# Context transposes for batches 1 to 3 moved from TensorE and ScalarE to DMA transposes on the SP queue

A Trainium2 kernel in raw Bass, reviewed for correctness before it was run.

## The reference

~~~python
import numpy as np
import jax
import jax.numpy as jnp
def _softmax(x, axis=-1):
    return jax.nn.softmax(x, axis=axis)
def _gelu(x):
    return jax.nn.gelu(x, approximate=True)
def _silu(x):
    return jax.nn.silu(x)
def _sigmoid(x):
    return jax.nn.sigmoid(x)
def _layernorm(x, axis=-1, eps=1e-05):
    m = jnp.mean(x, axis=axis, keepdims=True)
    v = jnp.var(x, axis=axis, keepdims=True)
    return (x - m) / jnp.sqrt(v + eps)
def _scatter_add(tgt, idx, src, axis=0):
    return tgt.at[idx].add(src)
def _segment_sum(src, seg, n):
    return jax.ops.segment_sum(src, seg, n)
kernel_name = 'mk_xattn_ffn_d1_seqx_r4_e16d03'
def setup_inputs(seed: int=0):
    np.random.seed(seed)
    _w = jnp.asarray
    def _rec_inputs():
        import jax
        import jax.numpy as jnp
        _rk = jax.random.key(seed)
        x = -7.109e-05 + 0.9999 * jax.random.normal(jax.random.fold_in(_rk, 1), (4, 512, 512), jnp.float32)
        _lenS = 512 - jax.random.randint(jax.random.fold_in(_rk, 7), (4,), 0, max(1, 512 // 4) + 1, jnp.int32)
        _lenS2 = 512 - jax.random.randint(jax.random.fold_in(_rk, 8), (4,), 0, max(1, 512 // 4) + 1, jnp.int32)
        _ctx_2048P = jax.random.normal(jax.random.fold_in(_rk, 11), (4, 16, 512), jnp.float32)
        _ctx_2048c = jax.random.dirichlet(jax.random.fold_in(_rk, 511), 0.3 * jnp.ones((16,), jnp.float32), (4, 512))
        _ctx_2048t = jnp.einsum('bsk,bkd->bsd', _ctx_2048c, _ctx_2048P)
        _ctx_2048t = _ctx_2048t * jax.lax.rsqrt(jnp.mean(jnp.square(_ctx_2048t)) + 1e-12) * 0.953939
        ctx_2048 = -3.05549e-07 + 0.0199987 * (_ctx_2048t + 0.3 * jax.random.normal(jax.random.fold_in(_rk, 611), (4, 512, 512), jnp.float32))
        return (x, ctx_2048)
    x, ctx_2048 = _rec_inputs()
    def _L0_xattn_setup():
        import jax, jax.numpy as jnp
        import numpy as np
        FP8_MAX = 448.0
        ACT_EPS = 0.0001
        W_EPS = 1e-06
        BLK = 128
        def quant_dequant_act_1x128(x):
            E, M, K = x.shape
            xb = x.reshape(E, M, K // BLK, BLK)
            amax = jnp.max(jnp.abs(xb), axis=-1, keepdims=True)
            safe = jnp.maximum(amax, ACT_EPS)
            q = (xb * (FP8_MAX / safe)).astype(jnp.float8_e4m3fn)
            return (q.astype(jnp.float32) * (safe / FP8_MAX)).reshape(E, M, K)
        def quant_dequant_weight_128x128(w):
            E, N, K = w.shape
            wb = w.reshape(E, N // BLK, BLK, K // BLK, BLK)
            amax = jnp.max(jnp.abs(wb), axis=(2, 4), keepdims=True)
            safe = jnp.maximum(amax, W_EPS)
            q = (wb * (FP8_MAX / safe)).astype(jnp.float8_e4m3fn)
            return (q.astype(jnp.float32) * (safe / FP8_MAX)).reshape(E, N, K)
        key = jax.random.key(seed)
        kx, kw = jax.random.split(key)
        E, M, K, N = (8, 1024, 512, 512)
        x = jax.random.normal(kx, (E, M, K), dtype=jnp.float32)
        weight = jax.random.normal(kw, (E, N, K), dtype=jnp.float32) * 0.02
        return {'x': x, 'weight': weight}
    _L0_xattn_all = _L0_xattn_setup()
    _L0_xattn_in = {k: v for k, v in _L0_xattn_all.items() if k in ()}
    del _L0_xattn_all
    def _L0_ffn_setup():
        import jax, jax.numpy as jnp
        import numpy as np
        H = 512
        I = 256
        K = 8
        E = 128
        TOPK = 4
        EPS = 1e-08
        key = jax.random.key(seed)
        ks = jax.random.split(key, 10)
        s = 0.02
        return {'x': jax.random.normal(ks[0], (4, 512, H), jnp.float32), 'w_router': jax.random.normal(ks[1], (H, E), jnp.float32) * s, 'w_gate': jax.random.normal(ks[2], (H, K * I), jnp.float32) * s, 'w_up': jax.random.normal(ks[3], (H, K * I), jnp.float32) * s, 'w_down': jax.random.normal(ks[4], (I, H), jnp.float32) * s, 'amplitudes': jax.random.normal(ks[5], (E, K, 2), jnp.float32) * 0.1, 'expert_scale': jnp.ones((E,), jnp.float32), 'shared_w_gate': jax.random.normal(ks[6], (H, 2 * I), jnp.float32) * s, 'shared_w_up': jax.random.normal(ks[7], (H, 2 * I), jnp.float32) * s, 'shared_w_down': jax.random.normal(ks[8], (2 * I, H), jnp.float32) * s}
    _L0_ffn_all = _L0_ffn_setup()
    _L0_ffn_in = {k: v for k, v in _L0_ffn_all.items() if k in ('w_router', 'w_gate', 'w_up', 'w_down', 'amplitudes', 'expert_scale', 'shared_w_gate', 'shared_w_up', 'shared_w_down')}
    del _L0_ffn_all
    return {'x': x, 'ctx_2048': ctx_2048, 'L0_ffn_w_router': _L0_ffn_in['w_router'], 'L0_ffn_w_gate': _L0_ffn_in['w_gate'], 'L0_ffn_w_up': _L0_ffn_in['w_up'], 'L0_ffn_w_down': _L0_ffn_in['w_down'], 'L0_ffn_amplitudes': _L0_ffn_in['amplitudes'], 'L0_ffn_expert_scale': _L0_ffn_in['expert_scale'], 'L0_ffn_shared_w_gate': _L0_ffn_in['shared_w_gate'], 'L0_ffn_shared_w_up': _L0_ffn_in['shared_w_up'], 'L0_ffn_shared_w_down': _L0_ffn_in['shared_w_down']}
def reference(x, ctx_2048, L0_ffn_w_router, L0_ffn_w_gate, L0_ffn_w_up, L0_ffn_w_down, L0_ffn_amplitudes, L0_ffn_expert_scale, L0_ffn_shared_w_gate, L0_ffn_shared_w_up, L0_ffn_shared_w_down):
    import jax
    import jax.numpy as jnp
    def _L0_xattn_ref(x, weight):
        import jax, jax.numpy as jnp
        import numpy as np
        FP8_MAX = 448.0
        ACT_EPS = 0.0001
        W_EPS = 1e-06
        BLK = 128
        def quant_dequant_act_1x128(x):
            E, M, K = x.shape
            xb = x.reshape(E, M, K // BLK, BLK)
            amax = jnp.max(jnp.abs(xb), axis=-1, keepdims=True)
            safe = jnp.maximum(amax, ACT_EPS)
            q = (xb * (FP8_MAX / safe)).astype(jnp.float8_e4m3fn)
            return (q.astype(jnp.float32) * (safe / FP8_MAX)).reshape(E, M, K)
        def quant_dequant_weight_128x128(w):
            E, N, K = w.shape
            wb = w.reshape(E, N // BLK, BLK, K // BLK, BLK)
            amax = jnp.max(jnp.abs(wb), axis=(2, 4), keepdims=True)
            safe = jnp.maximum(amax, W_EPS)
            q = (wb * (FP8_MAX / safe)).astype(jnp.float8_e4m3fn)
            return (q.astype(jnp.float32) * (safe / FP8_MAX)).reshape(E, N, K)
        xq = quant_dequant_act_1x128(x)
        wq = quant_dequant_weight_128x128(weight)
        return jnp.einsum('emk,enk->emn', xq, wq)
    def _L0_ffn_ref(x, w_router, w_gate, w_up, w_down, amplitudes, expert_scale, shared_w_gate, shared_w_up, shared_w_down):
        import jax, jax.numpy as jnp
        import numpy as np
        H = 512
        I = 256
        K = 8
        E = 128
        TOPK = 4
        EPS = 1e-08
        B, S, _ = x.shape
        T = B * S
        xt = x.reshape(T, H)
        probs = jax.nn.softmax(xt @ w_router, axis=-1)
        topk_p, topk_idx = jax.lax.top_k(probs, TOPK)
        topk_w = topk_p / (jnp.sum(topk_p, axis=-1, keepdims=True) + EPS)
        gate = (xt @ w_gate).reshape(T, K, I)
        up = (xt @ w_up).reshape(T, K, I)
        basis = jax.nn.silu(gate) * up
        p = amplitudes[..., 0] ** 2 + amplitudes[..., 1] ** 2
        mix = p / (jnp.sum(p, axis=-1, keepdims=True) + EPS)
        mix_sel = mix[topk_idx]
        mixed = jnp.einsum('tek,tki->tei', mix_sel, basis)
        down = jnp.einsum('tei,ih->teh', mixed, w_down)
        coeff = topk_w * expert_scale[topk_idx]
        out = jnp.einsum('teh,te->th', down, coeff)
        shared = jax.nn.silu(xt @ shared_w_gate) * (xt @ shared_w_up) @ shared_w_down
        out = out + shared
        return out.reshape(B, S, H)
    x = x + _L0_xattn_ref(_layernorm(x, axis=-1), ctx_2048)
    x = x + _L0_ffn_ref(_layernorm(x, axis=-1), L0_ffn_w_router, L0_ffn_w_gate, L0_ffn_w_up, L0_ffn_w_down, L0_ffn_amplitudes, L0_ffn_expert_scale, L0_ffn_shared_w_gate, L0_ffn_shared_w_up, L0_ffn_shared_w_down)
    return x
_drawn_inputs = setup_inputs
def setup_inputs(seed=0):
    import zlib
    import numpy as np
    out = dict(_drawn_inputs(seed))
    spreads = {'L0_ffn_expert_scale': (1.0, 0.6)}
    factors = {'L0_ffn_w_router': 8.0,
     'L0_ffn_w_gate': 4.639,
     'L0_ffn_w_up': 4.542,
     'L0_ffn_w_down': 4.53,
     'L0_ffn_amplitudes': 8.0,
     'L0_ffn_shared_w_gate': 2.759,
     'L0_ffn_shared_w_up': 2.702,
     'L0_ffn_shared_w_down': 2.705}
    for name, (base, spread) in spreads.items():
        noise = np.random.default_rng([zlib.crc32(name.encode()), seed]).standard_normal(out[name].shape)
        drawn = base * np.exp(spread * noise) if base else spread * noise
        out[name] = jnp.asarray(drawn.astype(out[name].dtype))
    for name, factor in factors.items():
        out[name] = (out[name] * factor).astype(out[name].dtype)
    return out
~~~

## The kernel before

This version passed the check below.

Parts that the change does not touch are left out, as marked.

~~~python
from contextlib import ExitStack
import concourse.bass as bass
from concourse import mybir
ALU = mybir.AluOpType
ACT = mybir.ActivationFunctionType
AX = mybir.AxisListType
F32 = mybir.dt.float32
F16 = mybir.dt.float16
BF16 = mybir.dt.bfloat16
U32 = mybir.dt.uint32
I32 = mybir.dt.int32
ABSMAX = bass.bass_isa.ReduceOp.absmax
P = 128
EXPONENT = 0x7F800000
FP8_MAX = 448.0
FP8_TINY = 2.0 ** -6
ROUND = 1.5 * 2.0 ** 20
ACT_EPS = 1e-4
W_EPS = 1e-6
LN_EPS = 1e-5
TOP_EPS = 1e-8
LN_GAIN = 2.0 ** 10
TO_2_14 = 2.0 ** -14
SMALLEST = 1e-30
# ... lines 25 to 39 left out
def build(nc, x, ctx, w_router, w_gate, w_up, w_down, amplitudes, expert_scale,
          s_gate, s_up, s_down, out):
    B, S, D = x.shape
    E = w_router.shape[1]
    I = w_down.shape[0]
    K = w_gate.shape[1] // I
    TOPK = 4
    KC = D // P
    NB = S // P
    TILES = B * NB
    CW = 512
    KPC = CW // I
    PAIRS = K // KPC
    IS = s_gate.shape[1]
    HW = I + IS
    HC = HW // P
    CHUNKS = 2 + 2 * (PAIRS + 1)
    DOWN = CHUNKS - 1
    GROUPS = [(0, 3)] + [(n, min(n + 2, CHUNKS)) for n in range(3, CHUNKS, 2)]
    assert IS == CW and D == CW and E == P and NB == 4 and KPC == 2 and KC == 4
    SLOT = {1: 0, 2: 1, 3: 2, 4: 3, 5: 5, 6: 6, 7: 4, 8: 0, 9: 1, 10: 2, DOWN: 3}
    ORDER = list(range(DOWN)) + [DOWN]
    LENT = {9: 5, 10: 6}
# ... lines 63 to 69 left out
    with ExitStack() as stack:
        def sb(name, shape, dt=F32):
            return stack.enter_context(nc.sbuf_tensor(name, shape, dt))
        def sem(name):
            return stack.enter_context(nc.semaphore(name))
# ... lines 75 to 166 left out
        def bank(name):
            return stack.enter_context(nc.psum_tensor(name, [P, 512], F32))
# ... lines 169 to 173 left out
        SIDE = HW // 2
# ... lines 175 to 180 left out
        consts = sem("consts")
        passed_dve = sem("passed_dve")
        mix_step = sem("mix_step")
        lane_flipped, lane_spread = sem("lane_flipped"), sem("lane_spread")
        w_summed, w_lane, w_hi_done, w_ready = sem("w_summed"), sem("w_lane"), sem("w_hi_done"), sem("w_ready")
        up_back_done = sem("up_back_done")
        ctx_maxed, ctx_lane = sem("ctx_maxed"), sem("ctx_lane")
        ctx_scaled_dve, ctx_scaled_act, ctx_scaled_pool = sem("ctx_scaled_dve"), sem("ctx_scaled_act"), sem("ctx_scaled_pool")
        ctx_mask, ctx_round_dve, ctx_round_pool = sem("ctx_mask"), sem("ctx_round_dve"), sem("ctx_round_pool")
        turned0, kept0, turned1, kept1 = sem("turned0"), sem("kept0"), sem("turned1"), sem("kept1")
        hT_in = [sem("hT_hi_in"), sem("hT_lo_in")]
        xT_in = sem("xT_in")
        zT_in = [sem("zT_hi_in"), sem("zT_lo_in")]
        y_done, y2_done = sem("y_done"), sem("y2_done")
        shared_abs = sem("shared_abs")
        stat_step, rstd_done = sem("stat_step"), sem("rstd_done")
        xq_step, x_round = sem("xq_step"), sem("x_round")
        att_full, att_step = sem("att_full"), sem("att_step")
        ln_step, rstd2_done = sem("ln_step"), sem("rstd2_done")
        z_hi_done, z_lo_done = sem("z_hi_done"), sem("z_lo_done")
        logit_full, top_step, exp_done = sem("logit_full"), sem("top_step"), sem("exp_done")
        weight_turned, weightT_kept = sem("weight_turned"), sem("weightT_kept")
        coef_full, coef_done = sem("coef_full"), sem("coef_done")
        gate_full, up_full, silu_done = sem("gate_full"), sem("up_full"), sem("silu_done")
        up_read, mix_acc = sem("up_read"), sem("mix_acc")
# ... lines 206 to 209 left out
        CTX_LANE, CTX_MASKS, CTX_ROUNDS = 4, 2, 2
        STAT_STEPS, RSTD_STEPS, XQ_STEPS, X_ROUNDS, ATT_STEPS, LN_STEPS = 4, 2, 7, 2, 16, 4
        TOP_STEPS, HID_STEPS, W_LANE, MIX_STEPS, MIX_ACC = 10, 6, 6, 6, 2 * PAIRS - 1
        HI, LO = 0, 1
        def lanes():
            out = [("ctx", 0)] + [("w", g) for g in range(len(GROUPS))]
            return out + [("ctx", b) for b in range(1, B)]
        LANES = lanes()
        def ctx_turns(t):
            j, b = t % NB, t // NB
            c = (b + 1) * NB
            if b + 1 >= B:
                return [], []
            if j == 1 and b > 0:
                return [], [c, c + 1]
            if j == 2:
                return ([], [c + 2, c + 3]) if b > 0 else ([c, c + 1], [c + 2, c + 3])
            return [], []
        def ctx_lanes_in(t):
            return t % NB == 0 and t > 0 and t // NB + 1 < B
        def uses0():
            out = [("ctx", c) for c in range(NB)] + [("z", 0), ("weight", 0), ("coef", 0), ("z", 1), ("weight", 1)]
            for t in range(1, TILES):
                front = t + 1 < TILES
                early, late = ctx_turns(t)
                if t % NB == 2 and t > 2:
                    early, late = late[:1], late[1:]
                out += [("coef", t)] + [("ctx", c) for c in early]
                out += [("ctx", c) for c in late] + [("weight", t + 1)] * front
            return out
        def uses1():
            def lane(what, i):
                return [("flip_" + what, i), ("spread_" + what, i)]
            out = lane("ctx", 0) + lane("w", 0) + [("x", 0)] + lane("w", 1) + [("x", 1)]
            out += lane("w", 2) + lane("w", 3) + [("z", 1)] + lane("w", 4) + lane("w", 5)
            for t in range(1, TILES):
                front, first = t + 1 < TILES, lane("ctx", 1) if t == 1 else []
                out += [("x", 2)] * (t == 1) + first
                if ctx_lanes_in(t):
                    out += lane("ctx", t // NB + 1)
            return out
        USES = [uses0(), uses1()]
        TURNS = [[use for use in uses if use[0] in ("ctx", "x", "z")] for uses in USES]
        def turn_of(bank, kind, i):
            return TURNS[bank].index((kind, i))
        def use(t, p):
# ... lines 256 to 258 left out
        def w_part(h, n):
            if n == 0:
                return wr[h][:].rearrange("p c w -> p (c w)")
            if n == DOWN:
                return wd[h][:].rearrange("p c w -> p (c w)")
            return wgu[:, n - 1, h].rearrange("p c w -> p (c w)")
        def w_staged(n):
            width = KC * E if n == 0 else HC * D if n == DOWN else KC * CW
            return y_out[:, 1, :] if n == 0 else stage[SLOT[n]][:, 0:width]
        def wait_scale(eng, n):
            group = [first <= n < end for first, end in GROUPS].index(True)
# ... lines 270 to 272 left out
        def wait_staged(eng, n):
            if n == 0:
                eng.wait_ge(router_in, 16)
            else:
                eng.wait_ge(stage_in[SLOT[n]], 16 * slot_uses(n) + (16 if n == DOWN else 0))
        def wait_first_tile(eng, n):
            p = (n - 1) // 2 - 1
            eng.wait_ge((gate_full, up_full)[(n - 1) % 2], use(0, p) + 1)
        def wait_ctx_rounded(eng, c):
            if c in (2, 3):
                eng.wait_ge(ctx_round_dve, CTX_ROUNDS * (c - 1))
            else:
                eng.wait_ge(ctx_round_pool, CTX_ROUNDS * (c + 1 if c < 2 else c - 1))
        def wait_z_turned(eng, t, h):
            if t >= 2:
                eng.wait_ge(zT_in[h], 16 * (t - 1))
            else:
                eng.wait_ge((turned0, turned1)[h], turn_of(h, "z", t) + 1)
        block = stack.enter_context(nc.Block())
        @block.sync
        def _(sp):
# ... lines 294 to 302 left out
            def load_chunk(n):
# ... lines 304 to 307 left out
                if slot_before(n):
                    wait_ready(sp, slot_before(n))
                    wait_first_tile(sp, slot_before(n))
                elif SLOT[n] == 4:
                    for c in (1, 3):
                        wait_ctx_rounded(sp, c)
                slot = stage[SLOT[n]]
                def put(dst0, src):
                    kc = src.shape[0] // P
                    w = src.shape[1]
                    sp.dma_start(slot[:, dst0:dst0 + kc * w].rearrange("p (c w) -> p c w", c=kc),
                                 src.rearrange("(c p) w -> p c w", p=P)).then_inc(stage_in[SLOT[n]], 16)
                if n == DOWN:
                    put(0, w_down)
                    put(I // P * D, s_down)
                else:
                    src = (s_gate, s_up) if n <= 2 else (w_gate, w_up)
                    col = 0 if n <= 2 else (n - 3) // 2 * CW
                    put(0, src[(n - 1) % 2][:, col:col + CW])
            def turn_h(s):
                wait_at(sp, down_full, s)
                sp.wait_ge(h_hi_done, s + 1)
                sp.dma_start_transpose(hT[HI][:], hs[HI][:]).then_inc(hT_in[HI], 16)
                sp.wait_ge(hid_step, HID_STEPS * (s + 1))
                sp.dma_start_transpose(hT[LO][:], hs[LO][:]).then_inc(hT_in[LO], 16)
            def turn_z(t):
                sp.wait_ge(up_full, use(t - 2, PAIRS - 1) + 1)
                sp.wait_ge(z_hi_done, t)
                sp.dma_start_transpose(zT[HI][:, t % 2], z[HI][:]).then_inc(zT_in[HI], 16)
                sp.wait_ge(z_lo_done, t)
                sp.dma_start_transpose(zT[LO][:, t % 2], z[LO][:]).then_inc(zT_in[LO], 16)
            def turn_x(t):
                sp.wait_ge(att_full, KC * t)
                sp.wait_ge(x_round, X_ROUNDS * (t + 1))
                sp.dma_start_transpose(x_qT[:], x_q[:]).then_inc(xT_in, 16)
            def store(s):
                sp.wait_ge(down_read, s + 1)
                sp.dma_start(out_t[s * P:(s + 1) * P, :], y_out[:, s % 2, :]).then_inc(stored[s % 2], 16)
            load_ctx(0, 0)
            load_x(0)
            for k in range(1, NB):
                load_ctx(0, k)
            load_chunk(0)
            load_chunk(1)
            sp.dma_start(amp[:], amplitudes).then_inc(small_in, 16)
            sp.dma_start(escale[:], expert_scale.rearrange("(e o) -> e o", o=1)).then_inc(small_in, 16)
            load_chunk(2)
            load_x(1)
            for n in (3, 4, 5, 6):
                load_chunk(n)
            load_x(2)
            for n in (7, 8, 9, 10, DOWN):
                load_chunk(n)
            wait_ready(sp, 7)
            wait_first_tile(sp, 7)
            for t in range(TILES):
                j, b = t % NB, t // NB
                if j == 0 and b + 1 < B:
                    for k in range(NB):
                        load_ctx(b + 1, k)
                if 3 <= t + 2 < TILES:
                    load_x(t + 2)
                if t >= 1:
                    turn_h(t - 1)
                if t == 2:
                    store(0)
                if t >= 2:
                    store(t - 1)
                if 2 <= t + 1 < TILES:
                    turn_z(t + 1)
                if 3 <= t + 2 < TILES:
                    turn_x(t + 2)
            turn_h(TILES - 1)
            store(TILES - 1)
            sp.wait_ge(stored[0], 16 * (TILES // 2))
            sp.wait_ge(stored[1], 16 * (TILES // 2))
        @block.gpsimd
        def _(pool):
            nc.gpsimd.memset(minus_half[:], -0.5).then_inc(made, 1)
            nc.gpsimd.iota(iota_i[:], [[1, P]], base=0, channel_multiplier=0).then_inc(made, 1)
            nc.gpsimd.memset(ones[:], 1.0).then_inc(made, 1)
            nc.gpsimd.memset(ident32[:], 0.0).then_inc(made, 1)
            pool.wait_ge(made, 4)
            nc.gpsimd.affine_select(out=ident32[:], in_=ident32[:], compare_op=ALU.not_equal, fill=1.0,
                                    base=0, pattern=[[-1, P]], channel_multiplier=1).then_inc(made, 1)
            nc.gpsimd.tensor_tensor(rstd[:], ones[:, 0:1], minus_half[:], ALU.pow).then_inc(made, 1)
            def scale_ctx(c):
                pool.wait_ge(ctx_lane, CTX_LANE * (c // NB + 1))
                k = c % NB
                c4 = lambda a: a.rearrange("p (c n) -> p c n", c=KC)
                nc.gpsimd.tensor_tensor(c4(ctx_in[:, k]), c4(ctx_in[:, k]),
                                        ctx_mul[:, k].unsqueeze(2).to_broadcast([P, KC, P]), ALU.mult
                                        ).then_inc(ctx_scaled_pool, 1)
            def round_ctx(c):
                k = c % NB
                ch = Chain(pool, ctx_round_pool, CTX_ROUNDS, c if c < 2 else c - 2)
                pool.wait_ge(ctx_mask, CTX_MASKS * (c + 1))
                ch.did(nc.gpsimd.tensor_tensor(ctx_in[:, k], ctx_in[:, k], ctx_m[:, k % 2], ALU.add))
                ch.sync()
                if c >= 2:
                    pool.wait_ge(turned0, turn_of(HI, "ctx", c - 2) + 1)
                ch.did(nc.gpsimd.tensor_tensor(ctx_q[:, k % 2], ctx_in[:, k], ctx_m[:, k % 2], ALU.subtract))
                ch.end()
            def rstd_of(t):
                pool.wait_ge(stat_step, STAT_STEPS * (t + 1))
                nc.gpsimd.tensor_tensor(rstd[:], var[:], minus_half[:], ALU.pow).then_inc(rstd_done, 1)
            def round_x(t):
                ch = Chain(pool, x_round, X_ROUNDS, t)
                pool.wait_ge(xq_step, XQ_STEPS * (t + 1))
                ch.did(nc.gpsimd.tensor_tensor(x_v[:], x_v[:], x_m[:], ALU.add))
                ch.sync()
                if t >= 1:
                    if t >= 4:
                        pool.wait_ge(xT_in, 16 * (t - 3))
                    else:
                        pool.wait_ge(turned1, turn_of(LO, "x", t - 1) + 1)
                ch.did(nc.gpsimd.tensor_tensor(x_q[:], x_v[:], x_m[:], ALU.subtract))
                ch.end()
            def rstd2_of(t):
                ch = Chain(pool, rstd2_done, RSTD_STEPS, t)
                pool.wait_ge(ln_step, LN_STEPS * t + 4)
                ch.did(nc.gpsimd.tensor_tensor(gain2[:], var2[:], minus_half[:], ALU.pow))
                ch.sync()
                ch.did(nc.gpsimd.tensor_tensor(shift2[:], neg_mean2[:], gain2[:], ALU.mult))
                ch.end()
            def mix_parts(t, p):
                pool.wait_ge(up_read, use(t, p) + 1)
                mixed = hid[:, t % 2, 0:I]
                one, two = part[:, p % 2, 0:I], part[:, p % 2, I:CW]
                done = MIX_ACC * t + max(2 * p - 1, 0)
                if p == 0:
                    wait_at(pool, hid_step, HID_STEPS * (t - 1))
                    nc.gpsimd.tensor_tensor(mixed, one, two, ALU.add).then_inc(mix_acc, 1)
                    return
                pool.wait_ge(mix_acc, done)
                nc.gpsimd.tensor_tensor(mixed, mixed, one, ALU.add).then_inc(mix_acc, 1)
                pool.wait_ge(mix_acc, done + 1)
                nc.gpsimd.tensor_tensor(mixed, mixed, two, ALU.add).then_inc(mix_acc, 1)
            pool.wait_ge(made, 6)
            rstd_of(0)
            round_ctx(0)
# ... lines 449 to 459 left out
            for t in range(1, TILES):
# ... lines 461 to 477 left out
                for c in late[:1]:
                    if t % NB == 1 or b == 0:
                        round_ctx(c)
                for c in late[1:]:
                    round_ctx(c)
                mix_parts(t, 1)
# ... lines 484 to 488 left out
        def _(act):
            def sum_w(n):
                wait_staged(act, n)
                if n in LENT:
                    wait_ready(act, LENT[n])
                    wait_first_tile(act, LENT[n])
                nc.scalar.activation(w_part(0, n).bitcast(BF16), w_staged(n), ACT.Abs,
                                     accum_out=w_max[:, n:n + 1]).then_inc(w_summed, 1)
            def scale_ctx(c):
                k = c % NB
                act.wait_ge(ctx_lane, CTX_LANE * (c // NB + 1))
                for kc in range(KC):
                    part_k = ctx_in[:, k, kc * P:(kc + 1) * P]
                    ins = nc.scalar.activation(part_k, part_k, ACT.Copy, scale=ctx_mul[:, k, kc:kc + 1])
                ins.then_inc(ctx_scaled_act, 1)
            def split_w(n):
                wait_scale(act, n)
                nc.scalar.activation(w_part(0, n), w_staged(n), ACT.Copy, scale=w_scale[:, n:n + 1]
                                     ).then_inc(w_hi_done, 1)
            def keep_ctx(c):
                b, k = c // NB, c % NB
                act.wait_ge(turned0, turn_of(HI, "ctx", c) + 1)
                if c == NB:
                    wait_ready(act, DOWN)
                nc.scalar.copy(ctx_qT[:, b, :, k * P:(k + 1) * P],
                               turned[0].bitcast(BF16)[:, 0:KC * P].rearrange("p (c n) -> p c n", c=KC)
                               ).then_inc(kept0, 1)
            def norm1(t):
                act.wait_ge(rstd_done, t + 1)
                wait_at(act, xq_step, XQ_STEPS * (t - 1) + 5)
                nc.scalar.activation(y[:], x_in[:, t % 2, :], ACT.Identity, bias=neg_mean[:]).then_inc(y_done, 1)
                act.wait_ge(y_done, 2 * t + 1)
                nc.scalar.activation(y[:], y[:], ACT.Copy, scale=rstd[:]).then_inc(y_done, 1)
            def keep_x(t):
                act.wait_ge(turned1, turn_of(LO, "x", t) + 1)
                wait_at(act, att_full, KC * t)
                nc.scalar.copy(x_qT[:].rearrange("p c n -> p (c n)"), turned[1].bitcast(BF16)[:, 0:KC * P]
                               ).then_inc(kept1, 1)
            def norm2(t):
                act.wait_ge(rstd2_done, RSTD_STEPS * (t + 1))
                if t == 1:
                    act.wait_ge(turned0, turn_of(HI, "z", 0) + 1)
                elif t > 1:
                    act.wait_ge(z_lo_done, t - 1)
                nc.scalar.activation(y2[:], x2[:, t % 3, :], ACT.Identity, bias=shift2[:], scale=gain2[:]
                                     ).then_inc(y2_done, 1)
                if t == 0:
                    return
                if t >= 2:
                    wait_z_turned(act, t - 1, HI)
                nc.scalar.activation(z[0][:], x2[:, t % 3, :], ACT.Identity, bias=shift2[:], scale=gain2[:]
                                     ).then_inc(z_hi_done, 1)
            def keep_z32():
                act.wait_ge(turned0, turn_of(HI, "z", 0) + 1)
                nc.scalar.copy(z32T.rearrange("p c n -> p (c n)"), turn_ps[0][:]).then_inc(kept0, 1)
            def keep_z(t):
                for h, full, kept in ((HI, turned0, kept0), (LO, turned1, kept1)):
                    act.wait_ge(full, turn_of(h, "z", t) + 1)
                    nc.scalar.copy(zT[h][:, t % 2].rearrange("p c n -> p (c n)"), turned[h][:, 0:KC * P]
                                   ).then_inc(kept, 1)
            def exps(t):
                nc.scalar.preload_act_table(ACT.Exp)
                act.wait_ge(top_step, TOP_STEPS * t + 4)
                nc.scalar.activation(prob[:], logit[:], ACT.Exp, bias=neg_max[:], accum_out=prob_sum[:]
                                     ).then_inc(exp_done, 1)
                nc.scalar.preload_act_table(ACT.Silu)
            def keep_weight(t):
                act.wait_ge(weight_turned, t + 1)
                wait_at(act, coef_full, t)
                nc.scalar.copy(weightT[:], turn_ps[0][:, side]).then_inc(weightT_kept, 1)
            def silus(t, p):
                k = use(t, p)
                act.wait_ge(gate_full, k + 1)
                wait_at(act, up_read, k - 1)
                n = chunk(p)
                nc.scalar.activation(silu[:, k % 2, :], gate_ps[k % 2][:], ACT.Silu,
                                     scale=w_back[:, n:n + 1] if t else 1.0 / LN_GAIN
                                     ).then_inc(silu_done, 1)
            def abs_shared(t):
                act.wait_ge(up_read, use(t, -1) + 1)
                nc.scalar.activation(hid_abs[:], hid[:, t % 2, I:HW], ACT.Abs,
                                     accum_out=shared_sum[:, t % 2:t % 2 + 1]).then_inc(shared_abs, 1)
            def h_hi(t):
                act.wait_ge(hid_step, HID_STEPS * t + 5)
                wait_at(act, hT_in[HI], 16 * t)
                nc.scalar.activation(hs[0][:], hid[:, t % 2, :], ACT.Copy, scale=hid_scale[:]
                                     ).then_inc(h_hi_done, 1)
# ... lines 576 to 610 left out
            split_w(7)
            keep_z(1)
            silus(0, 1)
            sum_w(9)
            silus(0, 2)
            sum_w(10)
            sum_w(DOWN)
            exps(1)
            split_w(8)
            silus(0, 3)
            for t in range(1, TILES):
                front, ahead = t + 1 < TILES, t + 2 < TILES
                early, late = ctx_turns(t)
                if t == 1:
                    keep_x(2)
                silus(t, -1)
                keep_weight(t)
                h_hi(t - 1)
                if t == 1:
                    split_w(9)
                silus(t, 0)
                if t == 1:
                    split_w(10)
                abs_shared(t)
                if front:
                    norm2(t + 1)
                if ahead:
                    norm1(t + 2)
                if t % NB == 2 and t > 2:
                    for c in late[:1]:
                        keep_ctx(c)
                silus(t, 1)
                if t == 1:
                    split_w(DOWN)
                for c in early[:1]:
                    keep_ctx(c)
                for c in late[:1]:
                    if t % NB == 1:
                        keep_ctx(c)
                for c in late[1:]:
                    if t % NB == 2 and t > 2:
                        keep_ctx(c)
                silus(t, 2)
                for c in early[1:]:
                    keep_ctx(c)
                for c in late[1:]:
                    if t % NB == 1:
                        keep_ctx(c)
                if front:
                    exps(t + 1)
                if t == 1:
                    scale_ctx(NB)
                    scale_ctx(NB + 1)
                if t == 2:
                    keep_ctx(late[0])
                silus(t, 3)
                if t == 2:
                    keep_ctx(late[1])
                if t == 1:
                    scale_ctx(NB + 2)
                    scale_ctx(NB + 3)
            h_hi(TILES - 1)
        @block.tensor
        def _(pe):
            HI_LO = ((0, 0), (0, 1), (1, 0))
            def bank_free(bank, kind, i):
                at = USES[bank].index((kind, i))
                if at == 0:
                    return
                was, n = USES[bank][at - 1]
                if was == "weight":
                    pe.wait_ge(weightT_kept, n + 1)
                elif was == "coef":
                    pe.wait_ge(coef_done, n + 1)
                elif was == "flip_ctx":
                    pe.wait_ge(ctx_lane, CTX_LANE * n + 1)
                elif was == "spread_ctx":
                    pe.wait_ge(ctx_lane, CTX_LANE * n + 3)
                elif was == "flip_w":
                    pe.wait_ge(w_lane, W_LANE * n + 1)
                elif was == "spread_w":
                    pe.wait_ge(w_lane, W_LANE * (n + 1))
                else:
                    pe.wait_ge((kept0, kept1)[bank], turn_of(bank, was, n) + 1)
            def flip_ctx(b):
                pe.wait_ge(ctx_maxed, NB * (b + 1))
# ... lines 697 to 710 left out
            def spread_w(g):
# ... lines 712 to 715 left out
                nc.tensor.matmul(turn_ps[1][:, SIDE:SIDE + n], ones[0:n, :], lane_diag[0:n, 0:n], start=True, stop=True
                                 ).then_inc(lane_spread, 1)
            def turn_ctx(c):
                wait_ctx_rounded(pe, c)
                bank_free(HI, "ctx", c)
                ps = turned[0].bitcast(BF16)
                for kc in range(KC):
                    cols = slice(kc * P, (kc + 1) * P)
                    mm = nc.tensor.transpose(ps[:, cols], ctx_q[:, c % 2, cols], identb[:])
                mm.then_inc(turned0, 1)
            def turn_x(t):
                pe.wait_ge(x_round, X_ROUNDS * (t + 1))
                bank_free(LO, "x", t)
                ps = turned[1].bitcast(BF16)
                for kc in range(KC):
                    mm = nc.tensor.transpose(ps[:, kc * P:(kc + 1) * P], x_q[:, kc * P:(kc + 1) * P], identb[:])
                mm.then_inc(turned1, 1)
            def attend(t, kc):
                if kc == 0:
                    if t >= 3:
                        pe.wait_ge(xT_in, 16 * (t - 2))
                    else:
                        pe.wait_ge(kept1, turn_of(LO, "x", t) + 1)
                    pe.wait_ge(kept0, turn_of(HI, "ctx", t // NB * NB + NB - 1) + 1)
                    wait_at(pe, down_read, t - 2)
                elif kc == 1:
                    wait_at(pe, top_step, TOP_STEPS * (t - 1) + 1 if t else 0)
                else:
                    pe.wait_ge(att_step, ATT_STEPS * t + (kc - 1) * NB)
                ps = (even_ps, odd_ps)[kc % 2]
                nc.tensor.matmul(ps[:], x_qT[:, kc, :], ctx_qT[:, t // NB, kc, :], start=True, stop=True
                                 ).then_inc(att_full, 1)
            def turn_z32():
                pe.wait_ge(y2_done, 1)
                bank_free(HI, "z", 0)
                for kc in range(KC):
                    mm = nc.tensor.transpose(turn_ps[0][:, kc * P:(kc + 1) * P], y2[:, kc * P:(kc + 1) * P], ident32[:])
                mm.then_inc(turned0, 1)
            def route32():
                pe.wait_ge(kept0, turn_of(HI, "z", 0) + 1)
                wait_staged(pe, 0)
                pe.wait_ge(att_step, ATT_STEPS)
# ... lines 758 to 761 left out
            def pair32(p, between={}):
                k, n = use(0, p), chunk(p)
                for i, (ps, full) in enumerate(((gate_ps[k % 2], gate_full), (up_ps[k % 2], up_full))):
                    for kc in range(KC):
                        if KC * i + kc in between:
                            between[KC * i + kc]()
                        if kc == 0:
                            pe.wait_ge(kept0, turn_of(HI, "z", 0) + 1)
                            wait_staged(pe, n + i)
                            wait_at(pe, (silu_done, up_read)[i], k - 1)
# ... lines 772 to 785 left out
            def route(t):
                if t >= 2:
                    pe.wait_ge(zT_in[HI], 16 * (t - 1))
                    pe.wait_ge(zT_in[LO], 16 * (t - 1))
                else:
                    pe.wait_ge(kept0, turn_of(HI, "z", t) + 1)
                    pe.wait_ge(kept1, turn_of(LO, "z", t) + 1)
                if t == 1:
                    wait_ready(pe, 0)
# ... lines 795 to 801 left out
                mm.then_inc(logit_full, 1)
            def pair(t, p, between={}):
                k, n = use(t, p), chunk(p)
                for i, (ps, full) in enumerate(((gate_ps[k % 2], gate_full), (up_ps[k % 2], up_full))):
# ... lines 806 to 818 left out
            def turn_weight(t):
                pe.wait_ge(top_step, TOP_STEPS * (t + 1) - 2)
                bank_free(HI, "weight", t)
                nc.tensor.transpose(turn_ps[0][:, side], weight[:], ident32[:]).then_inc(weight_turned, 1)
            def coefs(t):
                pe.wait_ge(weightT_kept, t + 1)
# ... lines 825 to 829 left out
            def down(t):
                if t == 0:
                    wait_ready(pe, DOWN)
                if t + 2 < TILES:
                    pe.wait_ge(att_step, ATT_STEPS * (t + 2) + 3 * NB)
# ... lines 835 to 848 left out
            spread_ctx(0)
            turn_ctx(0)
            flip_w(0)
            spread_w(0)
            turn_ctx(1)
            turn_ctx(2)
            turn_x(0)
            turn_ctx(3)
            for kc in range(KC):
                attend(0, kc)
            turn_z32()
            route32()
            pair32(-1, {1: lambda: flip_w(1), 4: lambda: spread_w(1), 6: lambda: [turn_x(1), attend(1, 0)]})
            pair32(0, {2: lambda: [attend(1, 1), flip_w(2)], 4: lambda: spread_w(2), 5: lambda: attend(1, 2),
                       7: lambda: [turn_weight(0), attend(1, 3)]})
            pair32(1, {2: lambda: coefs(0), 5: lambda: flip_w(3), 7: lambda: spread_w(3)})
            pair32(2, {5: lambda: [turn_z(1, HI), turn_z(1, LO)]})
            pair32(3, {0: lambda: route(1), 1: lambda: flip_w(4), 4: lambda: spread_w(4), 5: lambda: flip_w(5)})
            spread_w(5)
            for t in range(1, TILES):
                s, u = t - 1, t + 1
                front, lanes_now = u < TILES, ctx_lanes_in(t)
                early, late = ctx_turns(t)
                shared = {4: lambda: turn_weight(t)}
                if t == 1:
                    shared[2] = lambda: turn_x(2)
                if front:
                    shared[6] = lambda: attend(u, 0)
                    shared[7] = lambda: attend(u, 1)
                pair(t, -1, shared)
                zero = {0: lambda: coefs(t)}
                if front:
                    zero[2] = lambda: attend(u, 2)
                    zero[6] = lambda: attend(u, 3)
                pair(t, 0, zero)
                if t > 1:
                    down(s)
                if early:
                    pair(t, 1, {5: lambda: turn_ctx(early[0])})
                elif late and t % NB == 2:
                    pair(t, 1, {7: lambda: turn_ctx(late[0])})
                else:
                    pair(t, 1)
                third = {}
                second = {6: lambda: route(u)} if front else {}
                if t == 1:
                    third[1] = lambda: flip_ctx(1)
                    third[5] = lambda: spread_ctx(1)
                if late and t % NB == 2 and t > 2:
                    second[4] = lambda: turn_ctx(late[1])
                elif early:
                    second[3] = lambda: turn_ctx(early[1])
                    third[1] = lambda: turn_ctx(late[0])
                    third[6] = lambda: turn_ctx(late[1])
                elif late:
                    second[4] = lambda: turn_ctx(late[0])
                    third[3] = lambda: turn_ctx(late[1])
                if lanes_now:
                    third[1] = lambda: flip_ctx(t // NB + 1)
                    third[5] = lambda: spread_ctx(t // NB + 1)
                pair(t, 2, second)
                pair(t, 3, third)
                if t == 1:
                    down(s)
            down(TILES - 1)
        @block.vector
        def _(dve):
            def max_ctx(c):
                k = c % NB
# ... lines 918 to 920 left out
            def lane_ctx(b):
                n = NB * KC
                ch = Chain(dve, ctx_lane, CTX_LANE, b)
                dve.wait_ge(lane_flipped, LANES.index(("ctx", b)) + 1)
                ch.did(nc.vector.tensor_reduce(lane_top[0:n], turn_ps[1][0:n, side], AX.X, ALU.max))
                ch.sync()
                ch.did(nc.vector.tensor_scalar(lane_diag[0:n, 0:n], ident32[0:n, 0:n], lane_top[0:n], None, ALU.mult))
                return ch
            def scales_ctx(ch, b):
                n = NB * KC
                rows = ctx_scale[:, b * NB:(b + 1) * NB, :].rearrange("p t c -> p (t c)")
                dve.wait_ge(lane_spread, LANES.index(("ctx", b)) + 1)
                ch.did(nc.vector.tensor_scalar(rows, turn_ps[1][:, SIDE:SIDE + n], W_EPS, 1.0 / FP8_MAX, ALU.max, ALU.mult))
                ch.sync()
# ... lines 935 to 961 left out
            def round_ctx(c):
# ... lines 963 to 966 left out
                ch.sync()
                dve.wait_ge(turned0, turn_of(HI, "ctx", c - 2) + 1)
                ch.did(nc.vector.tensor_tensor(ctx_q[:, k % 2], ctx_in[:, k], ctx_m[:, k % 2], ALU.subtract))
                ch.end()
# ... lines 971 to 1079 left out
            def combine(t, p):
# ... lines 1081 to 1087 left out
                dve.wait_ge(coef_done, t + 1)
                wait_at(dve, mix_acc, MIX_ACC * t + max(2 * (p - 2), 0) + 1 if p >= 2 else MIX_ACC * (t - 1) + (2 * (p + 2)))
                for i in range(KPC):
                    cols = slice(i * I, (i + 1) * I)
# ... lines 1092 to 1299 left out
_INS = ["x", "ctx_2048", "L0_ffn_w_router", "L0_ffn_w_gate", "L0_ffn_w_up", "L0_ffn_w_down",
        "L0_ffn_amplitudes", "L0_ffn_expert_scale", "L0_ffn_shared_w_gate", "L0_ffn_shared_w_up",
        "L0_ffn_shared_w_down"]
def kernel(**inputs):
# ... lines 1304 to 1309 left out
    for name in _INS:
        a = _np.ascontiguousarray(inputs[name])
        arrays[f"in_{name}"] = a
        args.append(nc.dram_tensor(f"in_{name}", a.shape, _mybir.dt.from_np(a.dtype), kind="ExternalInput").ap())
    x = inputs["x"]
    args.append(nc.dram_tensor("out_0", x.shape, _mybir.dt.float32, kind="ExternalOutput").ap())
# ... lines 1316 to 1319 left out
~~~

## The change

The quantised context tiles of batches 1 to 3 were transposed on TensorE into `turn_ps[0]` and copied out by ScalarE. This version transposes them with `dma_start_transpose` straight from `ctx_q` into `ctx_qT`, counted by a new semaphore `ctxT_in`. That removes PE transposes and ScalarE copies from the steady loop and leaves the PSUM bank to the weight and coefficient uses. Batch 0 keeps the old path because it runs in the prologue.

~~~diff
--- before.py
+++ after.py
@@ -189,8 +189,9 @@
         ctx_mask, ctx_round_dve, ctx_round_pool = sem("ctx_mask"), sem("ctx_round_dve"), sem("ctx_round_pool")
         turned0, kept0, turned1, kept1 = sem("turned0"), sem("kept0"), sem("turned1"), sem("kept1")
         hT_in = [sem("hT_hi_in"), sem("hT_lo_in")]
         xT_in = sem("xT_in")
+        ctxT_in = sem("ctxT_in")
         zT_in = [sem("zT_hi_in"), sem("zT_lo_in")]
         y_done, y2_done = sem("y_done"), sem("y2_done")
         shared_abs = sem("shared_abs")
         stat_step, rstd_done = sem("stat_step"), sem("rstd_done")
@@ -230,13 +231,9 @@
         def uses0():
             out = [("ctx", c) for c in range(NB)] + [("z", 0), ("weight", 0), ("coef", 0), ("z", 1), ("weight", 1)]
             for t in range(1, TILES):
                 front = t + 1 < TILES
-                early, late = ctx_turns(t)
-                if t % NB == 2 and t > 2:
-                    early, late = late[:1], late[1:]
-                out += [("coef", t)] + [("ctx", c) for c in early]
-                out += [("ctx", c) for c in late] + [("weight", t + 1)] * front
+                out += [("coef", t)] + [("weight", t + 1)] * front
             return out
         def uses1():
             def lane(what, i):
                 return [("flip_" + what, i), ("spread_" + what, i)]
@@ -339,8 +336,14 @@
             def turn_x(t):
                 sp.wait_ge(att_full, KC * t)
                 sp.wait_ge(x_round, X_ROUNDS * (t + 1))
                 sp.dma_start_transpose(x_qT[:], x_q[:]).then_inc(xT_in, 16)
+            def turn_ctx(c):
+                b, k = c // NB, c % NB
+                if c == NB:
+                    wait_ready(sp, DOWN)
+                sp.wait_ge(ctx_round_pool, CTX_ROUNDS * (c - 1))
+                sp.dma_start_transpose(ctx_qT[:, b, :, k * P:(k + 1) * P], ctx_q[:, c % 2, :]).then_inc(ctxT_in, 16)
             def store(s):
                 sp.wait_ge(down_read, s + 1)
                 sp.dma_start(out_t[s * P:(s + 1) * P, :], y_out[:, s % 2, :]).then_inc(stored[s % 2], 16)
             load_ctx(0, 0)
@@ -372,10 +375,17 @@
                 if t == 2:
                     store(0)
                 if t >= 2:
                     store(t - 1)
+                early, late = ctx_turns(t)
+                if t % NB == 2 and t > 2:
+                    early, late = late[:1], late[1:]
+                for c in early:
+                    turn_ctx(c)
                 if 2 <= t + 1 < TILES:
                     turn_z(t + 1)
+                for c in late:
+                    turn_ctx(c)
                 if 3 <= t + 2 < TILES:
                     turn_x(t + 2)
             turn_h(TILES - 1)
             store(TILES - 1)
@@ -403,9 +413,11 @@
                 ch = Chain(pool, ctx_round_pool, CTX_ROUNDS, c if c < 2 else c - 2)
                 pool.wait_ge(ctx_mask, CTX_MASKS * (c + 1))
                 ch.did(nc.gpsimd.tensor_tensor(ctx_in[:, k], ctx_in[:, k], ctx_m[:, k % 2], ALU.add))
                 ch.sync()
-                if c >= 2:
+                if c >= NB + 2:
+                    pool.wait_ge(ctxT_in, 16 * (c - NB - 1))
+                elif c >= NB:
                     pool.wait_ge(turned0, turn_of(HI, "ctx", c - 2) + 1)
                 ch.did(nc.gpsimd.tensor_tensor(ctx_q[:, k % 2], ctx_in[:, k], ctx_m[:, k % 2], ALU.subtract))
                 ch.end()
             def rstd_of(t):
@@ -507,10 +519,8 @@
                                      ).then_inc(w_hi_done, 1)
             def keep_ctx(c):
                 b, k = c // NB, c % NB
                 act.wait_ge(turned0, turn_of(HI, "ctx", c) + 1)
-                if c == NB:
-                    wait_ready(act, DOWN)
                 nc.scalar.copy(ctx_qT[:, b, :, k * P:(k + 1) * P],
                                turned[0].bitcast(BF16)[:, 0:KC * P].rearrange("p (c n) -> p c n", c=KC)
                                ).then_inc(kept0, 1)
             def norm1(t):
@@ -619,9 +629,8 @@
             split_w(8)
             silus(0, 3)
             for t in range(1, TILES):
                 front, ahead = t + 1 < TILES, t + 2 < TILES
-                early, late = ctx_turns(t)
                 if t == 1:
                     keep_x(2)
                 silus(t, -1)
                 keep_weight(t)
@@ -635,38 +644,18 @@
                 if front:
                     norm2(t + 1)
                 if ahead:
                     norm1(t + 2)
-                if t % NB == 2 and t > 2:
-                    for c in late[:1]:
-                        keep_ctx(c)
                 silus(t, 1)
                 if t == 1:
                     split_w(DOWN)
-                for c in early[:1]:
-                    keep_ctx(c)
-                for c in late[:1]:
-                    if t % NB == 1:
-                        keep_ctx(c)
-                for c in late[1:]:
-                    if t % NB == 2 and t > 2:
-                        keep_ctx(c)
                 silus(t, 2)
-                for c in early[1:]:
-                    keep_ctx(c)
-                for c in late[1:]:
-                    if t % NB == 1:
-                        keep_ctx(c)
                 if front:
                     exps(t + 1)
                 if t == 1:
                     scale_ctx(NB)
                     scale_ctx(NB + 1)
-                if t == 2:
-                    keep_ctx(late[0])
                 silus(t, 3)
-                if t == 2:
-                    keep_ctx(late[1])
                 if t == 1:
                     scale_ctx(NB + 2)
                     scale_ctx(NB + 3)
             h_hi(TILES - 1)
@@ -735,9 +724,12 @@
                     if t >= 3:
                         pe.wait_ge(xT_in, 16 * (t - 2))
                     else:
                         pe.wait_ge(kept1, turn_of(LO, "x", t) + 1)
-                    pe.wait_ge(kept0, turn_of(HI, "ctx", t // NB * NB + NB - 1) + 1)
+                    if t >= NB:
+                        pe.wait_ge(ctxT_in, 16 * NB * (t // NB))
+                    else:
+                        pe.wait_ge(kept0, turn_of(HI, "ctx", NB - 1) + 1)
                     wait_at(pe, down_read, t - 2)
                 elif kc == 1:
                     wait_at(pe, top_step, TOP_STEPS * (t - 1) + 1 if t else 0)
                 else:
@@ -867,9 +859,8 @@
             spread_w(5)
             for t in range(1, TILES):
                 s, u = t - 1, t + 1
                 front, lanes_now = u < TILES, ctx_lanes_in(t)
-                early, late = ctx_turns(t)
                 shared = {4: lambda: turn_weight(t)}
                 if t == 1:
                     shared[2] = lambda: turn_x(2)
                 if front:
@@ -882,28 +873,14 @@
                     zero[6] = lambda: attend(u, 3)
                 pair(t, 0, zero)
                 if t > 1:
                     down(s)
-                if early:
-                    pair(t, 1, {5: lambda: turn_ctx(early[0])})
-                elif late and t % NB == 2:
-                    pair(t, 1, {7: lambda: turn_ctx(late[0])})
-                else:
-                    pair(t, 1)
+                pair(t, 1)
                 third = {}
                 second = {6: lambda: route(u)} if front else {}
                 if t == 1:
                     third[1] = lambda: flip_ctx(1)
                     third[5] = lambda: spread_ctx(1)
-                if late and t % NB == 2 and t > 2:
-                    second[4] = lambda: turn_ctx(late[1])
-                elif early:
-                    second[3] = lambda: turn_ctx(early[1])
-                    third[1] = lambda: turn_ctx(late[0])
-                    third[6] = lambda: turn_ctx(late[1])
-                elif late:
-                    second[4] = lambda: turn_ctx(late[0])
-                    third[3] = lambda: turn_ctx(late[1])
                 if lanes_now:
                     third[1] = lambda: flip_ctx(t // NB + 1)
                     third[5] = lambda: spread_ctx(t // NB + 1)
                 pair(t, 2, second)
~~~

## The check

The check is the build for the chip, then a run in the instruction-level simulator with its race detector on. The run must end, and the outputs must be finite and agree with the reference within bounds. The ways it can end:

A. it passes
B. a data race: two accesses to the same memory (SBUF, PSUM or DRAM) that nothing orders, a PSUM bank conflict among them
C. a semaphore race: a wait that different increments can meet, or an increment or clear that is not ordered with a wait and can change what the wait sees
D. deadlock or hang: instructions wait on each other for ever, whether the build finds the cycle, the simulator stops, or the run times out
E. NaN or inf turns up in an output or on the way
F. wrong values: finite, but they differ from the reference by more than the check allows
G. a read of memory that was never written or still holds another tile's data, or an access out of bounds
H. the build refuses the kernel: no space, an operand or instruction that the hardware rules do not allow, or a check of the builder such as low-precision accumulation
I. the chip stops the program with an error

## The review, before the run

**Schedule.** `ctx_turns` gives c=4,5 early and 6,7 late at t=2. It gives 8,9 late at t=5, 10,11 at t=6, 12,13 at t=9 and 14,15 at t=10. SP splits the t=6 and t=10 pairs around `turn_z`. All twelve tiles are issued once, in rising c.

**Rounded data to the DMA.** `ctx_round_pool` reaches 2*(c-1) after tile c, because the chain index is c-2. SP waits `CTX_ROUNDS * (c - 1)`, which is exact.

**`ctx_q` reuse.** There are two slots, chosen by c % 2. Tiles 4 and 5 wait on `turned0` of tiles 2 and 3, which still exist in `TURNS`. From c=6 Pool waits `ctxT_in >= 16 * (c - NB - 1)`: 16 for c=6 (tile 4 read), 32 for c=7 (tile 5 read). The totals are right only if completions arrive in issue order.

**`ctxT_in`, the least trusted place.** At t=2 SP runs `turn_ctx(4)` then `turn_ctx(5)`.
- The second waits only for `ctx_round_pool >= 8`. Round 5 depends on `turned0` and the mask, never on `ctxT_in`. Both DMAs can therefore be in flight, each adding 16 to the same semaphore.
- Pool's wait for 16 before it overwrites `ctx_q[:, 0]` can be met by tile 5's increments, or by a mix, while tile 4 is still being read.
- The wait for 32 has the same weakness. Tile 6 may be issued as soon as round 6 is done, while tile 5 is unconfirmed.
- The wait for 80 before round 10 comes after tiles 8 and 9 are issued, and the t=9/10 group repeats that order; whether both are still outstanding by then is not traced here.

The Trainium skill's DMA page says completion is not FIFO per issuing engine and asks for one semaphore per in-flight slot. The visible older code keeps to that for its reused buffers: `hT_in` and `zT_in` are split HI/LO, `stored` by parity, `stage_in` by slot. `turn_x` waits for `att_full` before reusing `xT_in`. The new semaphore breaks the pattern; two semaphores by c % 2 would match the two slots.

**`attend`.** It waits 64, 128 and 192, each the full total for a batch. Tile 8 cannot be issued before `attend(4)`: SP first passes `turn_h(4)`, which needs tile 4's hidden result. These waits are sound.

**`ctx_qT`.** Each batch has its own slice. The staging guard `wait_ready(…, DOWN)` moved to SP at c == NB. Later tiles follow it in SP order. ScalarE's reads of the staged DOWN weights should precede the ready count, though that code is not shown.

**PSUM bank 0.** `uses0` becomes coef(t), weight(t+1). `bank_free` for the weight then waits `coef_done >= t + 1`, as already happened on tiles without context turns. The `turned0`/`kept0` indices for ctx 0–3, z 0 and z 1 are unchanged. No visible caller asks `turn_of` for ctx 4 or later.

**Deadlock.** Round 6 now waits for SP, which first passes `store(1)` and so needs `down_read >= 2`. SP ran `store(t-1)` before `turn_z(t+1)` already, and `route(t+1)` sits inside `pair(t, 2)`. The down read must therefore precede `combine(t, 2)` on VectorE. Rounds 6 and 7 need only tiles 4 and 5, issued before `turn_z(3)`. Rounds 8 to 11 need tiles from earlier groups. No cycle found.

**Transpose streams.** All DMA transposes are on SP, so two descriptor streams do not meet.

**Layout and numerics.** The result is [P, KC, P], as for `x_qT`, but the middle step is strided and the source row is a slice of a two-slot tile. The bf16 values only move, so rounding is unaffected. A builder objection to the strided destination is a small risk.

**Leftovers.** `early` and `late` are gone from ScalarE and PE along with every use there.

Chances: A 0.20, B 0.08, C 0.58, D 0.05, E 0.01, F 0.02, G 0.01, H 0.04, I 0.01.

Forecast: C

## The result

The version failed with a semaphore race.

~~~text
SemaphoreRace: Pool (I-500) waits for semaphore $141 ctxT_in >= 16, which can be met by SP (I-122) (incremented it to 16) and also by SP (I-124) (incremented it to 32): on hardware the wait may pass after either.
~~~

## The repair

A later version passed the same check. Against the failing version:

~~~diff
--- before.py
+++ after.py
@@ -184,19 +184,19 @@
         lane_flipped, lane_spread = sem("lane_flipped"), sem("lane_spread")
         w_summed, w_lane, w_hi_done, w_ready = sem("w_summed"), sem("w_lane"), sem("w_hi_done"), sem("w_ready")
         up_back_done = sem("up_back_done")
         ctx_maxed, ctx_lane = sem("ctx_maxed"), sem("ctx_lane")
         ctx_scaled_dve, ctx_scaled_act, ctx_scaled_pool = sem("ctx_scaled_dve"), sem("ctx_scaled_act"), sem("ctx_scaled_pool")
         ctx_mask, ctx_round_dve, ctx_round_pool = sem("ctx_mask"), sem("ctx_round_dve"), sem("ctx_round_pool")
         turned0, kept0, turned1, kept1 = sem("turned0"), sem("kept0"), sem("turned1"), sem("kept1")
         hT_in = [sem("hT_hi_in"), sem("hT_lo_in")]
         xT_in = sem("xT_in")
-        ctxT_in = sem("ctxT_in")
+        ctxT_in = [sem(f"ctxT_in{i}") for i in range(2)]
         zT_in = [sem("zT_hi_in"), sem("zT_lo_in")]
         y_done, y2_done = sem("y_done"), sem("y2_done")
         shared_abs = sem("shared_abs")
         stat_step, rstd_done = sem("stat_step"), sem("rstd_done")
         xq_step, x_round = sem("xq_step"), sem("x_round")
         att_full, att_step = sem("att_full"), sem("att_step")
         ln_step, rstd2_done = sem("ln_step"), sem("rstd2_done")
         z_hi_done, z_lo_done = sem("z_hi_done"), sem("z_lo_done")
         logit_full, top_step, exp_done = sem("logit_full"), sem("top_step"), sem("exp_done")
@@ -336,19 +336,19 @@
             def turn_x(t):
                 sp.wait_ge(att_full, KC * t)
                 sp.wait_ge(x_round, X_ROUNDS * (t + 1))
                 sp.dma_start_transpose(x_qT[:], x_q[:]).then_inc(xT_in, 16)
             def turn_ctx(c):
                 b, k = c // NB, c % NB
                 if c == NB:
                     wait_ready(sp, DOWN)
                 sp.wait_ge(ctx_round_pool, CTX_ROUNDS * (c - 1))
-                sp.dma_start_transpose(ctx_qT[:, b, :, k * P:(k + 1) * P], ctx_q[:, c % 2, :]).then_inc(ctxT_in, 16)
+                sp.dma_start_transpose(ctx_qT[:, b, :, k * P:(k + 1) * P], ctx_q[:, c % 2, :]).then_inc(ctxT_in[c % 2], 16)
             def store(s):
                 sp.wait_ge(down_read, s + 1)
                 sp.dma_start(out_t[s * P:(s + 1) * P, :], y_out[:, s % 2, :]).then_inc(stored[s % 2], 16)
             load_ctx(0, 0)
             load_x(0)
             for k in range(1, NB):
                 load_ctx(0, k)
             load_chunk(0)
             load_chunk(1)
@@ -409,19 +409,19 @@
                                         ctx_mul[:, k].unsqueeze(2).to_broadcast([P, KC, P]), ALU.mult
                                         ).then_inc(ctx_scaled_pool, 1)
             def round_ctx(c):
                 k = c % NB
                 ch = Chain(pool, ctx_round_pool, CTX_ROUNDS, c if c < 2 else c - 2)
                 pool.wait_ge(ctx_mask, CTX_MASKS * (c + 1))
                 ch.did(nc.gpsimd.tensor_tensor(ctx_in[:, k], ctx_in[:, k], ctx_m[:, k % 2], ALU.add))
                 ch.sync()
                 if c >= NB + 2:
-                    pool.wait_ge(ctxT_in, 16 * (c - NB - 1))
+                    pool.wait_ge(ctxT_in[c % 2], 16 * ((c - NB) // 2))
                 elif c >= NB:
                     pool.wait_ge(turned0, turn_of(HI, "ctx", c - 2) + 1)
                 ch.did(nc.gpsimd.tensor_tensor(ctx_q[:, k % 2], ctx_in[:, k], ctx_m[:, k % 2], ALU.subtract))
                 ch.end()
             def rstd_of(t):
                 pool.wait_ge(stat_step, STAT_STEPS * (t + 1))
                 nc.gpsimd.tensor_tensor(rstd[:], var[:], minus_half[:], ALU.pow).then_inc(rstd_done, 1)
             def round_x(t):
                 ch = Chain(pool, x_round, X_ROUNDS, t)
@@ -720,19 +720,20 @@
                     mm = nc.tensor.transpose(ps[:, kc * P:(kc + 1) * P], x_q[:, kc * P:(kc + 1) * P], identb[:])
                 mm.then_inc(turned1, 1)
             def attend(t, kc):
                 if kc == 0:
                     if t >= 3:
                         pe.wait_ge(xT_in, 16 * (t - 2))
                     else:
                         pe.wait_ge(kept1, turn_of(LO, "x", t) + 1)
                     if t >= NB:
-                        pe.wait_ge(ctxT_in, 16 * NB * (t // NB))
+                        for i in range(2):
+                            pe.wait_ge(ctxT_in[i], 8 * NB * (t // NB))
                     else:
                         pe.wait_ge(kept0, turn_of(HI, "ctx", NB - 1) + 1)
                     wait_at(pe, down_read, t - 2)
                 elif kc == 1:
                     wait_at(pe, top_step, TOP_STEPS * (t - 1) + 1 if t else 0)
                 else:
                     pe.wait_ge(att_step, ATT_STEPS * t + (kc - 1) * NB)
                 ps = (even_ps, odd_ps)[kc % 2]
                 nc.tensor.matmul(ps[:], x_qT[:, kc, :], ctx_qT[:, t // NB, kc, :], start=True, stop=True
~~~

## Why

**The fault.** The new semaphore counts every context transpose of batches 1 to 3:

`sp.dma_start_transpose(ctx_qT[:, b, :, k * P:(k + 1) * P], ctx_q[:, c % 2, :]).then_inc(ctxT_in, 16)`

Pool then reads a particular tile out of that total before it overwrites a `ctx_q` slot:

`pool.wait_ge(ctxT_in, 16 * (c - NB - 1))`

NB is 4 and the branch begins at c = 6, so the waits are 16, 32, 48 and so on. Only c = 6 waits for 16. That wait is meant to say that tile 4 has left slot 0.

**The order of events.** At t = 2 `ctx_turns` gives early tiles 4 and 5.
- SP issues tile 4, then tile 5. These are the first two increments of `ctxT_in`.
- Once tile 4 is issued, tile 5 is held only by `sp.wait_ge(ctx_round_pool, CTX_ROUNDS * (c - 1))`, which is 8. Round 5 waits for its mask and for `turned0` of tile 3, never for `ctxT_in`.
- So nothing puts tile 4's completion before tile 5's issue, and 32 increments can be under way together.
- Pool's wait for 16 can then pass on tile 4's increments, on tile 5's, or on some of each.

The message shows this pair: the wait `>= 16`, one SP transfer that took the count to 16 and another that took it to 32. By the count above they are tiles 4 and 5.

By reading, the same weakness recurs wherever Pool waits for part of a total that has two tiles outstanding. An example is 32 for round 7, with tiles 5 and 6. The message shows only the first wait.

**The repair.** Three lines remove the fault:
- `ctxT_in = [sem(f"ctxT_in{i}") for i in range(2)]` makes one semaphore per `ctx_q` slot.
- `.then_inc(ctxT_in[c % 2], 16)` counts each tile on the semaphore of its own slot.
- `pool.wait_ge(ctxT_in[c % 2], 16 * ((c - NB) // 2))` waits for exactly the earlier tiles of that slot. Round 6 waits for 16 (tile 4), round 7 for 16 (tile 5), round 8 for 32 (tiles 4 and 6).

This cures the fault. Tile c + 2 cannot be issued before `ctx_round_pool` counts round c + 2, and that round first waits for tile c on the same semaphore. Each semaphore therefore has at most one transfer in flight, and each wait names one completion.

The change in `attend` follows from the split. Each semaphore gets two tiles per batch, so `8 * NB * (t // NB)` is 32, 64 and 96. The old wait of 64, 128 and 192 asked for whole totals. The next batch's first context tile (8 or 12) cannot be issued before the first `attend` that needs the total (`attend(4, 0)` or `attend(8, 0)`) has passed its wait, since SP first runs `turn_h(4)` or `turn_h(8)`. The later `attend` waits of the batch ask for a count already reached. By reading, that wait was sound; no run isolates it.

The removed ScalarE copies and PE transposes, `uses0` and the moved `wait_ready(sp, DOWN)` have nothing to do with the message. They stand unchanged in the passing version.

**Not settled.** Whether other waits on the single semaphore would also have been reported, and whether the simulator would have produced wrong values. Neither was run.

## On a chip

It can do harm on a chip. The Trainium skill's DMA page states that a transfer runs on up to 16 engines that finish independently, each counted on the semaphore as its data lands, and that two transfers in flight on one semaphore can satisfy a wait before the earlier one has landed. Here Pool could then overwrite `ctx_q[:, 0]` while tile 4 is still being read and spoil part of `ctx_qT`; how often the timing would allow it is not shown.

## The review in hindsight

The review named both the cause and the letter. The deciding step was to ask what holds back the second transfer, rather than whether the totals add up: "The second waits only for `ctx_round_pool >= 8`. Round 5 depends on `turned0` and the mask, never on `ctxT_in`." From that it followed that Pool's wait for 16 "can be met by tile 5's increments, or by a mix", and the message reports that either of the two transfers can meet it.

The count alone would have passed the code, since 16, 32, 48 are the right totals if completions come in issue order. The review stated that condition and then looked for a line that enforces it.

Its suggestion of "two semaphores by c % 2" is the repair that passed. Its finding that the `attend` waits are sound fits the repair's arithmetic, though no run tests it alone. The strided DMA destination, which it kept as a small risk of a build refusal, is unchanged in the version that passed.

## What to carry to other kernels

When work moves from an engine to DMA, do not carry over "wait for the n-th increment" on a single semaphore unchecked: TensorE matmuls complete in program order, while DMA completions from one queue need not. For each wait on a DMA semaphore, list the transfers that can be in flight on it when the wait runs. If a later one can be issued before the awaited one is known to be complete, give each buffer slot its own semaphore, and check that reuse of the slot orders successive transfers on it. For a wait on the full total of everything issued so far, check whether anything further can be issued on that semaphore before the total is first known to be reached.
